# A change to a kernel

A Trainium2 kernel in raw Bass. Each change is traced through the code before it is run; then its result is given, and at the end why.

## The inputs

From the reference program:

~~~python
kernel_name = 'mk_seq_preln_d1_jaxref_r4_45c061'
~~~

The reference program's inputs, by name, type and shape:

~~~text
L0_attn_x: float32 [4, 512, 512]
L0_attn_Wq: float32 [512, 512]
L0_attn_Wk: float32 [512, 512]
L0_attn_Wv: float32 [512, 512]
L0_attn_Wo: float32 [512, 512]
L0_attn_Wg1: float32 [512, 32]
L0_attn_Wg2: float32 [32, 512]
L0_attn_norm_weight: float32 [512]
L0_ffn_gate_W_packed: int32 [4096, 256]
L0_ffn_gate_scales: float32 [4096, 16]
L0_ffn_up_W_packed: int32 [4096, 256]
L0_ffn_up_scales: float32 [4096, 16]
L0_ffn_down_W_packed: int32 [512, 2048]
L0_ffn_down_scales: float32 [512, 128]
~~~

## The kernel

This version passes the check below. Parts that the changes do not touch are left out, as marked.

~~~python
from contextlib import ExitStack
import numpy as np
import concourse.bass as bass
from concourse import mybir
from concourse.alu_op_type import AluOpType as ALU
ACT = mybir.ActivationFunctionType
F32 = mybir.dt.float32
F32R = mybir.dt.float32r
F16 = mybir.dt.float16
I32 = mybir.dt.int32
P = 128
BATCH, SEQ, EMBED = 4, 512, 512
HEADS, HD = 16, 32
MLP = 4096
KT = EMBED // P
CHUNKS = SEQ // P
TILES = BATCH * CHUNKS
QB = 4
BLK = 256
BLOCKS = MLP // BLK
UNITS = 3
TB = 512
TBS = TILES * P // TB
LN_EPS, RMS_EPS = 1e-5, 1e-6
GELU_C, GELU_A = 0.7978845608028654, 0.044715
RSQRT_SEED = 1597463007.0
GATE, UP, DOWN = range(UNITS)
def shape_constants():
    f = np.float32
    half = HD // 2
    theta = np.power(f(10000.0), f(-2.0) * np.arange(half, dtype=f) / f(HD)).astype(f)
    ang = np.arange(SEQ, dtype=f)[:, None] * theta[None, :]
    cos, sin = np.cos(ang.astype(np.float64)), np.sin(ang.astype(np.float64))
    rot = np.stack([np.concatenate([cos, cos], 1), np.concatenate([-sin, sin], 1)], 0) * 0.5
    rot = rot.reshape(2, CHUNKS, P, HD).transpose(2, 0, 1, 3).astype(f)
    lam = -(2.0 ** (-8.0 * (np.arange(HEADS) + 1.0) / HEADS)).astype(f).astype(np.float64)
    i = np.arange(P)
    diff = (i[None, :] - i[:, None]).astype(np.float64)
    mask = np.where(diff[None] >= 0, np.exp(lam[:, None, None] * np.maximum(diff[None], 0)), 0.0)
    mask = mask.reshape(KT, QB, P, P).transpose(2, 1, 0, 3).astype(f)
    decay_q = np.exp(lam[:, None] * (i[None, :] + 1.0)).reshape(KT, QB, P)
    decay_q = np.repeat(decay_q.transpose(1, 0, 2), HD, axis=0).astype(f)
    decay_k = np.exp(lam[None, :] * (P - 1.0 - i[:, None])).astype(f)
    lam_c = np.repeat(np.exp(lam * P).reshape(KT, QB).T, HD, axis=0).astype(f)
    c = np.ascontiguousarray
    return {"rot": c(rot), "mask": c(mask), "decay_q": c(decay_q), "decay_k": c(decay_k),
            "lam_c": c(lam_c), "ident": np.eye(P, dtype=f)}
def build(nc, x, wq, wk, wv, wo, wg1, wg2, norm_w, packed, scales,
          rot, mask, decay_q, decay_k, lam_c, ident, out):
    ctx = ExitStack()
    with ctx:
        def sb(name, shape, dt=F32, scope=ctx):
            return scope.enter_context(nc.sbuf_tensor(name, shape, dt))
        def sem(name):
            return ctx.enter_context(nc.semaphore(name))
        acc = sb("acc", [P, TILES, EMBED])
        idt = sb("idt", [P, P])
        pk = sb("pk", [P, UNITS, 512], I32)
        sc = sb("sc", [P, UNITS, 512])
# ... lines 60 to 67 left out
        nt_v = sb("nt_v", [P, 16])
        nt_t = sb("nt_t", [P, 16])
        bst = sb("bst", [P, 6])
        bst1 = sb("bst1", [P, TILES, 6])
        with ExitStack() as early:
            w_in = sb("w_in", [P, 3, KT * 512], F32, early)
        wh0 = sb("wh0", [P, UNITS, 1024], F32R)
        wl0 = sb("wl0", [P, UNITS, 1024], F32R)
        with ExitStack() as att_w:
            w_hi = [sb(f"w_hi{n}", [P, KT, 512], F32R, att_w) for n in range(4)]
            w_lo = [sb(f"w_lo{n}", [P, KT, 512], F32R, att_w) for n in range(4)]
        x1h = sb("x1h", [P, TBS, KT, TB], F32R)
        x1l = sb("x1l", [P, TBS, KT, TB], F32R)
        with ExitStack() as att:
            g1h = sb("g1h", [P, KT, P], F32R, att)
            g1l = sb("g1l", [P, KT, P], F32R, att)
            g2s = sb("g2s", [P, 512], F32R, att)
            nw = sb("nw", [P, KT], F32, att)
            rotT = sb("rotT", [P, 2, CHUNKS, HD], F32, att)
            maskT = sb("maskT", [P, QB, 512], F32, att)
            dqT = sb("dqT", [P, KT, P], F32, att)
            dkT = sb("dkT", [P, HEADS], F32, att)
            lamT = sb("lamT", [P, KT], F32, att)
            xn = sb("xn", [P, 512], F32, att)
            xth = sb("xth", [P, KT, P], F32R, att)
            xtl = sb("xtl", [P, KT, P], F32R, att)
            qa = sb("qa", [P, 2, 512], F32, att)
            rb = sb("rb", [P, 2, 512], F32, att)
            qr = sb("qr", [P, 2, 512], F32, att)
            g1_in = rb[:, 1, 0:KT * HD].rearrange("p (k d) -> p k d", k=KT)
            g2_in = rb[:, 0, :]
            kd = sb("kd", [P, 512], F32, att)
            qT = sb("qT", [P, KT, P], F32, att)
            kT = sb("kT", [P, KT, P], F32, att)
            qdT = sb("qdT", [P, KT, P], F32, att)
            g4 = sb("g4", [P, P], F32R, att)
            g4h = sb("g4h", [P, P], F32R, att)
            vs = sb("vs", [P, 2, 512], F32, att)
            tg = sb("tg", [P, 512], F32, att)
            pr = sb("pr", [P, QB, 512], F32, att)
            st = sb("st", [P, KT, P], F32, att)
            xg = sb("xg", [P, 512], F32, att)
            sq = sb("sq", [P, 512], F32, att)
            oth = sb("oth", [P, KT, P], F32R, att)
            otl = sb("otl", [P, KT, P], F32R, att)
            ms = sb("ms", [P, HEADS], F32, att)
            rr = sb("rr", [P, HEADS], F32, att)
        wh1 = sb("wh1", [P, UNITS, 1024], F32R)
        wl1 = sb("wl1", [P, UNITS, 1024], F32R)
        hx = [sb(f"hx{n}", [P, 512]) for n in range(2)]
        hh = [sb(f"hh{n}", [P, 512], F32R) for n in range(2)]
        hl = [sb(f"hl{n}", [P, 512], F32R) for n in range(2)]
        wh, wl = [wh0, wh1], [wl0, wl1]
        bank = [ctx.enter_context(nc.psum_tensor(f"bank{n}", [P, 512], F32)) for n in range(8)]
        BQ, BK, BS, BV, BO = bank[0], bank[1], bank[2:6], bank[6], bank[7]
        BG, BU, BY = bank[0:4:2], bank[1:4:2], bank[4:8]
        BX = [bank[n] for n in (1, 6, 1, 6, 5, 6, 5, 6, 5, 6, 7, 6, 4, 5, 6, 7)]
# ... lines 125 to 144 left out
        s_st0 = sem("s_st0")
        xn_done = sem("xn_done")
        xt_ps, xt_hi, xt_lo = sem("xt_ps"), sem("xt_hi"), sem("xt_lo")
        qk_ps, g1_ps, v_ps, gate_ps = sem("qk_ps"), sem("g1_ps"), sem("v_ps"), sem("gate_ps")
        g_hi, g_lo = sem("g_hi"), sem("g_lo")
        qk_tanh, qk_silu = sem("qk_tanh"), sem("qk_silu")
        v_sb, gate_tanh = sem("v_sb"), sem("gate_tanh")
        rope_a, rope_b, rope_c = sem("rope_a"), sem("rope_b"), sem("rope_c")
        kd_done = sem("kd_done")
        qkt_ps, qt_sb, kt_sb, qd_sb = sem("qkt_ps"), sem("qt_sb"), sem("kt_sb"), sem("qd_sb")
        score_ps, prob_sb = sem("score_ps"), sem("prob_sb")
        inter_ps, o_ps, kv_ps = sem("inter_ps"), sem("o_ps"), sem("kv_ps")
        st_scaled, st_done = sem("st_scaled"), sem("st_done")
        xg_done, sq_done, ms_done, on_done = (sem("xg_done"), sem("sq_done"), sem("ms_done"),
                                              sem("on_done"))
        ot_ps, ot_hi, ot_lo, wo_ps = sem("ot_ps"), sem("ot_hi"), sem("ot_lo"), sem("wo_ps")
        x1_done, x1_row, bn_done = sem("x1_done"), sem("x1_row"), sem("bn_done")
        bst_done, ln2_done = sem("bst_done"), sem("ln2_done")
        dq_bits, dq_f, dq_hi, dq_lo = sem("dq_bits"), sem("dq_f"), sem("dq_hi"), sem("dq_lo")
        n2_done = sem("n2_done")
        x1t_ps, x1t_hi, x1t_lo = sem("x1t_ps"), sem("x1t_hi"), sem("x1t_lo")
        g_ps = [sem(f"g_ps{n}") for n in range(2)]
        u_ps = [sem(f"u_ps{n}") for n in range(2)]
        h_sq = [sem(f"h_sq{n}") for n in range(2)]
        h_arg = [sem(f"h_arg{n}") for n in range(2)]
# ... lines 170 to 176 left out
        NT = 11
        def batches(eng, body, last_tile):
            for c in range(CHUNKS):
                body(0, c)
            with eng.Fori(1, BATCH - 1) as b:
                for c in range(CHUNKS):
                    body(b, c)
            for c in range(CHUNKS - 1):
                body(BATCH - 1, c)
            last_tile()
        def near_end(b, c, ahead):
            return isinstance(b, int) and b * CHUNKS + c + ahead >= TILES
        def at_start(b, c):
            return isinstance(b, int) and b == 0 and c == 0
        def kvs(b, c):
            return b * (CHUNKS - 1) + c
        block = ctx.enter_context(nc.Block())
        @block.sync
        def _(sp):
            xv = x.rearrange("b (c p) d -> p (b c) d", p=P)
            w_view = [w.rearrange("(k p) n -> p k n", p=P) for w in (wq, wk, wv, wo)]
            def load_x(b):
                sp.dma_start(acc[:, 4 * b:4 * b + 4, :], xv[:, 4 * b:4 * b + 4, :]
                             ).then_inc(s_x[b], 16)
            def load_w(n, slot):
                sp.dma_start(w_in[:, slot, :].rearrange("p (k n) -> p k n", k=KT),
                             w_view[n]).then_inc(s_w[n], 16)
            load_x(0)
            sp.dma_start(idt[:], ident).then_inc(s_id, 16)
            load_w(0, 0)
            load_w(1, 1)
# ... lines 208 to 222 left out
            def load_unit(q, u):
                sp.dma_start(pk[:, u, :], packed[bass.ds(q * UNITS + u, 1), :, :]
                             .rearrange("a p w -> p (a w)")).then_inc(s_unit[u], 16)
                src = scales[bass.ds(q * UNITS + u, 1), :, :].rearrange("a r w -> (a r) w")
                sp.dma_start(sc[:, u, :], src.unsqueeze(1).broadcast_to([8, 16, 512])
                             ).then_inc(s_unit[u], 16)
            for u in range(UNITS):
                load_unit(0, u)
            with sp.Fori(1, BLOCKS) as q:
                for u in range(UNITS):
                    sp.wait_ge(dq_f, q * UNITS - UNITS + u + 1)
                    load_unit(q, u)
            ov = out.rearrange("b (c p) d -> p (b c) d", p=P)
            for tb in range(TBS):
                for j in range(4):
                    sp.wait_ge(y_add, 4 * (TBS * (BLOCKS - 1) + tb) + j + 1)
                    sp.dma_start(ov[:, 4 * tb + j, :], acc[:, 4 * tb + j, :]
                                 ).then_inc(s_out, 16)
            sp.wait_ge(s_out, 16 * TILES)
        @block.scalar
        def _(act):
            A = nc.scalar.activation
            def weight_hi(n, slot):
                act.wait_ge(s_w[n], 16)
                A(w_hi[n][:], w_in[:, slot, :].rearrange("p (k n) -> p k n", k=KT),
                  ACT.Copy).then_inc(s_whi, 1)
            def norm1(t, ln):
                act.wait_ge(s_r1, ln)
                act.wait_ge(xt_ps, t)
                A(xn[:], acc[:, bass.ds(t, 1), :].rearrange("p a d -> p (a d)"), ACT.Identity,
                  bias=nm1[:, bass.ds(t, 1)], scale=r1[:, bass.ds(t, 1)]).then_inc(xn_done, 1)
            def xt_hi_(t):
                act.wait_ge(xt_ps, t + 1)
                act.wait_ge(v_ps, t)
                A(xth[:], BV[:].rearrange("p (k t) -> p k t", k=KT), ACT.Copy).then_inc(xt_hi, 1)
            def gate_low(t):
                act.wait_ge(g1_ps, t + 1)
                act.wait_ge(gate_ps, t)
                A(g4h[64:128, :], BS[3][64:128, 0:P], ACT.Copy)
                A(g4[0:64, :], BS[3][0:64, 0:P], ACT.Copy).then_inc(g_hi, 1)
            def tanh_qk(t):
                act.wait_ge(qk_ps, t + 1)
                act.wait_ge(qk_silu, t)
                if not (isinstance(t, int) and t == 0):
                    act.wait_ge(rope_c, t)
                A(qa[:, 0, :], BQ[:], ACT.Tanh, scale=0.5)
                A(qa[:, 1, :], BK[:], ACT.Tanh, scale=0.5).then_inc(qk_tanh, 1)
            def v_copy(t, par):
                act.wait_ge(v_ps, t + 1)
                if not (isinstance(t, int) and t < 2):
                    act.wait_ge(o_ps, t - 1)
                A(vs[:, par, :], BV[:], ACT.Copy).then_inc(v_sb, 1)
            def tanh_gate(t):
                act.wait_ge(gate_ps, t + 1)
                act.wait_ge(xg_done, t)
                A(tg[:], BS[3][:], ACT.Tanh, scale=0.5).then_inc(gate_tanh, 1)
            def square(t):
                act.wait_ge(xg_done, t + 1)
                act.wait_ge(ot_ps, t)
                A(sq[:], xg[:], ACT.Square).then_inc(sq_done, 1)
            def ot_hi_(t):
                act.wait_ge(ot_ps, t + 1)
                act.wait_ge(wo_ps, t)
                A(oth[:], BO[:].rearrange("p (k t) -> p k t", k=KT), ACT.Copy).then_inc(ot_hi, 1)
            def unit_hi(k, u, par):
                act.wait_ge(dq_f, k + 1)
                A(wh[par][:, bass.ds(u, 1), :].rearrange("p a w -> p (a w)"),
                  wf[:].rearrange("p a w -> p (a w)"), ACT.Copy).then_inc(dq_hi, 1)
            weight_hi(0, 0)
            norm1(0, 1)
# ... lines 293 to 297 left out
            A(g1h[:].rearrange("p k (r d) -> p k r d", r=4),
              g1_in.unsqueeze(2).broadcast_to([P, KT, 4, HD]), ACT.Copy).then_inc(s_ghi, 1)
            for r in range(4):
                A(g2s[32 * r:32 * r + 32, :], g2_in[32 * r:32 * r + 32, :],
                  ACT.Copy).then_inc(s_ghi, 1)
            tanh_qk(0)
            gate_low(0)
            v_copy(0, 0)
            xt_hi_(1)
            norm1(2, 1)
            tanh_gate(0)
            act.wait_ge(s_wob, 1)
            A(w_hi[3][:], w_in[:, 0, :].rearrange("p (k n) -> p k n", k=KT),
              ACT.Copy).then_inc(s_whi, 1)
            def tile(b, c):
                t = CHUNKS * b + c
                act.wait_ge(qkt_ps, t + 1)
                act.wait_ge(score_ps, QB * t)
                A(qT[:], BS[0][:].rearrange("p (k t) -> p k t", k=KT), ACT.Copy).then_inc(qt_sb, 1)
                A(kT[:], BS[1][:].rearrange("p (k t) -> p k t", k=KT), ACT.Copy).then_inc(kt_sb, 1)
                if not at_start(b, c):
                    square(t - 1)
                if c == 3 and not near_end(b, c, 1):
                    unit_hi(b, b, 0)
                if not near_end(b, c, 1):
                    tanh_qk(t + 1)
                    gate_low(t + 1)
                if not at_start(b, c):
                    ot_hi_(t - 1)
                if not near_end(b, c, 1):
                    v_copy(t + 1, (c + 1) % 2)
                if not near_end(b, c, 2):
                    xt_hi_(t + 2)
                if not near_end(b, c, 3):
                    ahead = (c + 3) // CHUNKS + 1
                    norm1(t + 3, b + ahead)
                if not near_end(b, c, 1):
                    tanh_gate(t + 1)
            def x1t_hi_(t):
                act.wait_ge(x1t_ps, t + 1)
                A(x1h[:, t // 4, :, P * (t % 4):P * (t % 4) + P],
                  BX[t][:].rearrange("p (k t) -> p k t", k=KT), ACT.Copy).then_inc(x1t_hi, 1)
            def last_tile():
                t = TILES - 1
                act.wait_ge(qkt_ps, t + 1)
                act.wait_ge(score_ps, QB * t)
                A(qT[:], BS[0][:].rearrange("p (k t) -> p k t", k=KT), ACT.Copy).then_inc(qt_sb, 1)
                A(kT[:], BS[1][:].rearrange("p (k t) -> p k t", k=KT), ACT.Copy).then_inc(kt_sb, 1)
                square(t - 1)
                x1t_hi_(0)
                x1t_hi_(1)
                ot_hi_(t - 1)
                x1t_hi_(2)
                x1t_hi_(3)
                square(t)
                x1t_hi_(4)
                x1t_hi_(5)
            batches(act, tile, last_tile)
            def step(q, par_q, tb):
                s = TBS * q + tb
                at = s if isinstance(s, int) else None
                for par in range(2):
                    act.wait_ge(g_ps[par], s + 1)
                    act.wait_ge(h_lo[par], s)
                    A(hx[par][:], BG[par][:], ACT.Square).then_inc(h_sq[par], 1)
                    act.wait_ge(h_arg[par], s + 1)
                    A(hx[par][:], hx[par][:], ACT.Tanh, scale=GELU_C * GELU_A
                      ).then_inc(h_tanh[par], 1)
                    if at == 0 and par == 0:
                        ot_hi_(TILES - 1)
                    if par == 1 and tb >= 1 and not (isinstance(q, int) and q == BLOCKS - 1) and at != 1:
                        unit_hi(UNITS * (q + 1) + tb - 1, tb - 1, 1 - par_q)
                    act.wait_ge(h_prod[par], s + 1)
                    act.wait_ge(y_ps[par], s)
                    A(hh[par][:], hx[par][:], ACT.Copy).then_inc(h_hi[par], 1)
                    if at == 0 and par == 0:
                        x1t_hi_(6)
                        x1t_hi_(7)
# ... lines 376 to 384 left out
        def _(dve):
            V = nc.vector
            def newton(steps, v, n, r, base, scale, eps):
                vv, tt = nt_v[:, 0:n], nt_t[:, 0:n]
                k = [0]
                def done(ins):
                    k[0] += 1
                    ins.then_inc(steps, 1)
                    dve.wait_ge(steps, base + k[0])
                done(V.tensor_scalar(vv, v, scale, eps, ALU.mult, ALU.add))
# ... lines 395 to 403 left out
            def stats(b):
                dve.wait_ge(s_x[b], 16)
                for t in range(CHUNKS * b, CHUNKS * b + CHUNKS):
                    V.bn_stats(bst1[:, t, :], acc[:, t, :]).then_inc(s_bn1, 1)
            def stats_r(b):
                rows = slice(CHUNKS * b, CHUNKS * b + CHUNKS)
                for t in range(CHUNKS * b, CHUNKS * b + CHUNKS):
                    dve.wait_ge(s_bn1, t + 1)
                    V.bn_aggr(ln1[:, t, :], bst1[:, t, :]).then_inc(s_ln1, 1)
                dve.wait_ge(s_ln1, CHUNKS * b + CHUNKS)
                newton(s_ntl, ln1[:, rows, 1], CHUNKS, r1[:, rows], NT * b, 1.0, LN_EPS)
                V.scalar_tensor_tensor(out=nm1[:, rows], in0=ln1[:, rows, 0], scalar=-1.0,
                                       in1=r1[:, rows], op0=ALU.mult, op1=ALU.mult
                                       ).then_inc(s_r1, 1)
            def weight_lo(n, slot, his):
                dve.wait_ge(s_whi, his)
                V.tensor_tensor(w_lo[n][:], w_in[:, slot, :].rearrange("p (k n) -> p k n", k=KT),
                                w_hi[n][:].bitcast(F32), ALU.subtract).then_inc(s_wlo, 1)
            def xt_lo_(t):
                dve.wait_ge(xt_hi, t + 1)
                V.tensor_tensor(xtl[:], BV[:].rearrange("p (k t) -> p k t", k=KT),
                                xth[:].bitcast(F32), ALU.subtract).then_inc(xt_lo, 1)
            def gate_low(t):
                dve.wait_ge(g_hi, t + 1)
                V.tensor_tensor(g4[64:128, :], BS[3][64:128, 0:P], g4h[64:128, :].bitcast(F32),
                                ALU.subtract).then_inc(g_lo, 1)
            def silu_qk(t):
                dve.wait_ge(qk_tanh, t + 1)
                V.scalar_tensor_tensor(out=qa[:, 0, :], in0=qa[:, 0, :], scalar=1.0, in1=BQ[:],
                                       op0=ALU.add, op1=ALU.mult)
                V.scalar_tensor_tensor(out=qa[:, 1, :], in0=qa[:, 1, :], scalar=1.0, in1=BK[:],
                                       op0=ALU.add, op1=ALU.mult).then_inc(qk_silu, 1)
            def gated(t):
                dve.wait_ge(o_ps, t + 1)
                dve.wait_ge(gate_tanh, t + 1)
                dve.wait_ge(on_done, t)
                V.scalar_tensor_tensor(out=xg[:], in0=tg[:], scalar=1.0, in1=BO[:],
                                       op0=ALU.add, op1=ALU.mult).then_inc(xg_done, 1)
            def normed(t):
                dve.wait_ge(sq_done, t + 1)
                V.tensor_reduce(ms[:], sq[:].rearrange("p (h d) -> p h d", d=HD),
                                mybir.AxisListType.X, ALU.add).then_inc(ms_done, 1)
                dve.wait_ge(ms_done, t + 1)
                newton(s_nt, ms[:], HEADS, rr[:], NT * t, 1.0 / HD, 4 * RMS_EPS)
                V.tensor_tensor(sq[:].rearrange("p (h d) -> p h d", d=HD),
                                xg[:].rearrange("p (h d) -> p h d", d=HD),
                                rr[:].unsqueeze(2).broadcast_to([P, HEADS, HD]),
                                ALU.mult).then_inc(on_done, 1)
            def ot_lo_(t):
                dve.wait_ge(ot_hi, t + 1)
                V.tensor_tensor(otl[:], BO[:].rearrange("p (k t) -> p k t", k=KT),
                                oth[:].bitcast(F32), ALU.subtract).then_inc(ot_lo, 1)
            def add_x1(t):
                dve.wait_ge(wo_ps, t + 1)
                row = acc[:, bass.ds(t, 1), :].rearrange("p a d -> p (a d)")
                wo = BS[2] if isinstance(t, int) and t == TILES - 1 else BQ
                V.tensor_tensor(sq[:], row, wo[:], ALU.add).then_inc(x1_done, 1)
                dve.wait_ge(x1_done, t + 1)
                V.bn_stats(bst[:], sq[:]).then_inc(bn_done, 1)
                V.tensor_scalar(row, sq[:], 1.0, None, ALU.mult).then_inc(x1_row, 1)
                dve.wait_ge(bn_done, t + 1)
                V.tensor_scalar(bst1[:, bass.ds(t, 1), :].rearrange("p a d -> p (a d)"), bst[:],
                                1.0, None, ALU.mult).then_inc(bst_done, 1)
# ... lines 467 to 483 left out
            def unit_scale(k, u):
                dve.wait_ge(dq_bits, 5 * k + 5)
                dve.wait_ge(dq_lo, k)
                s = sc[:, bass.ds(u, 1), :].rearrange("p a w -> p w a")
                V.scalar_tensor_tensor(out=wf[:].rearrange("p a w -> p w a"),
                                       in0=nib[:].bitcast(F16).rearrange("p (w a) -> p w a", a=2),
                                       scalar=16384.0, in1=s.broadcast_to([P, 512, 2]),
                                       op0=ALU.mult, op1=ALU.mult).then_inc(dq_f, 1)
# ... lines 492 to 504 left out
            def rope_of(b, c, t, ct):
                flat = "p a (h d) -> p (a h) d"
                dve.wait_ge(qk_silu, t + 1)
                dve.wait_ge(qkt_ps, t)
                if b is not None:
                    dve.wait_ge(kd_done, kvs(b, min(c + 1, CHUNKS - 1)))
                V.tensor_tensor(qr[:].rearrange(flat, d=HD), qa[:].rearrange(flat, d=HD),
                                rotT[:, 0, ct, :].unsqueeze(1).broadcast_to([P, 2 * HEADS, HD]),
                                ALU.mult).then_inc(rope_a, 1)
# ... lines 514 to 523 left out
            for r in (1, 3):
                V.tensor_tensor(g2s[32 * r:32 * r + 32, :], g2_in[32 * r:32 * r + 32, :],
                                g2s[32 * r:32 * r + 32, :].bitcast(F32),
                                ALU.subtract).then_inc(s_glo, 1)
            V.memset(st[:], 0.0).then_inc(s_st0, 1)
            silu_qk(0)
            gate_low(0)
# ... lines 531 to 535 left out
            for k in range(KT):
                ins = V.tensor_scalar(w_in[:, 0, 512 * k:512 * k + 512],
                                      w_in[:, 0, 512 * k:512 * k + 512], nw[:, k:k + 1], None,
                                      ALU.mult)
            ins.then_inc(s_wob, 1)
            stats(1)
            stats_r(1)
            def tile(b, c):
                t = CHUNKS * b + c
                if not at_start(b, c):
                    gated(t - 1)
                dve.wait_ge(qt_sb, t + 1)
                dve.wait_ge(o_ps, t)
                V.tensor_tensor(qdT[:], BS[0][:].rearrange("p (k t) -> p k t", k=KT), dqT[:],
                                ALU.mult).then_inc(qd_sb, 1)
                if not at_start(b, c):
                    normed(t - 1)
                if not near_end(b, c, 1):
                    gate_low(t + 1)
                    silu_qk(t + 1)
                if not at_start(b, c):
                    ot_lo_(t - 1)
                else:
                    weight_lo(3, 0, 4)
                if not near_end(b, c, 1):
                    rope_of(b, c, t + 1, (c + 1) % CHUNKS)
                for r in range(QB):
                    dve.wait_ge(score_ps, QB * t + r + 1)
                    V.tensor_tensor(pr[:, r, :], BS[r][:], maskT[:, r, :],
                                    ALU.mult).then_inc(prob_sb, 1)
                if not near_end(b, c, 2):
                    xt_lo_(t + 2)
                if not at_start(b, c):
                    add_x1(t - 1)
                if c < CHUNKS - 1:
                    dve.wait_ge(kv_ps, kvs(b, c) + 1)
                    if c:
                        dve.wait_ge(st_scaled, b * (CHUNKS - 2) + c)
                    else:
                        dve.wait_ge(inter_ps, b * (CHUNKS - 1))
                    for r in range(QB):
                        rows, cols = slice(32 * r, 32 * r + 32), slice(32 * r, 32 * r + 32)
                        kv = BK[rows, :].rearrange("p (g n) -> p g n", g=KT)[:, :, cols]
                        if c:
                            ins = V.tensor_tensor(st[rows, :, cols], st[rows, :, cols], kv, ALU.add)
                        else:
                            ins = V.tensor_copy(st[rows, :, cols], kv)
                    ins.then_inc(st_done, 1)
                if isinstance(b, int) and b == 0:
                    if c in (0, 3):
                        stats({0: 2, 3: 3}[c])
                    if c in (1, 3):
                        stats_r({1: 2, 3: 3}[c])
                if c == 2 and not near_end(b, c, 4):
                    unit_bits(b, b, [32] * UNITS)
                    unit_scale(b, b)
                if isinstance(b, int) and b == BATCH - 1 and c == 1:
                    stats2(0)
            def x1t_lo_(t):
                dve.wait_ge(x1t_hi, t + 1)
                cols = slice(P * (t % 4), P * (t % 4) + P)
                V.tensor_tensor(x1l[:, t // 4, :, cols],
                                BX[t][:].rearrange("p (k t) -> p k t", k=KT),
                                x1h[:, t // 4, :, cols].bitcast(F32), ALU.subtract
                                ).then_inc(x1t_lo, 1)
            def last_tile():
                t = TILES - 1
                gated(t - 1)
                dve.wait_ge(qt_sb, t + 1)
                dve.wait_ge(o_ps, t)
                V.tensor_tensor(qdT[:], BS[0][:].rearrange("p (k t) -> p k t", k=KT), dqT[:],
                                ALU.mult).then_inc(qd_sb, 1)
                normed(t - 1)
                x1t_lo_(0)
                x1t_lo_(1)
                for r in range(QB):
                    dve.wait_ge(score_ps, QB * t + r + 1)
                    V.tensor_tensor(pr[:, r, :], BS[r][:], maskT[:, r, :],
                                    ALU.mult).then_inc(prob_sb, 1)
                    if r == 0:
                        ot_lo_(t - 1)
                x1t_lo_(2)
                x1t_lo_(3)
                add_x1(t - 1)
                gated(t)
                x1t_lo_(4)
                x1t_lo_(5)
                normed(t)
            batches(dve, tile, last_tile)
            def add_y(s, tb):
                dve.wait_ge(y_ps[1], s + 1)
                for j in range(4):
                    row = acc[:, 4 * tb + j, :]
                    V.tensor_tensor(row, row, BY[j][:], ALU.add).then_inc(y_add, 1)
            def step(q, par_q, tb):
                s = TBS * q + tb
                at = s if isinstance(s, int) else None
                dequant = tb >= 1 and not (isinstance(q, int) and q == BLOCKS - 1)
                k = UNITS * (q + 1) + tb - 1
                for par in range(2):
                    dve.wait_ge(h_sq[par], s + 1)
                    V.scalar_tensor_tensor(out=hx[par][:], in0=hx[par][:], scalar=1.0 / GELU_A,
                                           in1=BG[par][:], op0=ALU.add, op1=ALU.mult
                                           ).then_inc(h_arg[par], 1)
                    if par == 0 and dequant:
                        unit_bits(k, tb - 1, [32 * (q + 2) if n == tb - 1 else 0
                                              for n in range(UNITS)])
                    if par == 1 and dequant and at != 1:
                        if tb == 1:
                            dve.wait_ge(y_ps[1], s - 1)
# ... lines 646 to 652 left out
                    V.scalar_tensor_tensor(out=hx[par][:], in0=hx[par][:], scalar=0.5,
                                           in1=BU[par][:], op0=ALU.mult, op1=ALU.mult
                                           ).then_inc(h_prod[par], 1)
                    if par == 0 and not (isinstance(s, int) and s == 0):
                        add_y(s - 1, (tb - 1) % TBS)
                    if at == 0 and par == 0:
# ... lines 659 to 679 left out
        def _(pool):
            def rope_b_(t, c):
# ... lines 682 to 684 left out
                for s in range(2):
                    ins = nc.gpsimd.tensor_tensor(
# ... lines 687 to 689 left out
                        .broadcast_to([P, 2 * HEADS, HD // 2]), ALU.mult)
                ins.then_inc(rope_b, 1)
                pool.wait_ge(rope_a, t + 1)
                pool.wait_ge(rope_b, t + 1)
                nc.gpsimd.tensor_tensor(qr[:], qr[:], rb[:], ALU.add).then_inc(rope_c, 1)
            def decay_k_(b, c, t):
                pool.wait_ge(rope_c, t + 1)
                pool.wait_ge(kv_ps, kvs(b, c))
                nc.gpsimd.tensor_tensor(kd[:].rearrange("p (h d) -> p h d", d=HD),
                                        qr[:, 1, :].rearrange("p (h d) -> p h d", d=HD),
                                        dkT[:].unsqueeze(2).broadcast_to([P, HEADS, HD]),
                                        ALU.mult).then_inc(kd_done, 1)
            def unit_lo(k, u, par):
                pool.wait_ge(dq_hi, k + 1)
                nc.gpsimd.tensor_tensor(
                    wl[par][:, bass.ds(u, 1), :].rearrange("p a w -> p (a w)"),
                    wf[:].rearrange("p a w -> p (a w)"),
                    wh[par][:, bass.ds(u, 1), :].rearrange("p a w -> p (a w)").bitcast(F32),
                    ALU.subtract).then_inc(dq_lo, 1)
# ... lines 709 to 715 left out
            def tile(b, c):
                t = CHUNKS * b + c
                if c == 3 and not near_end(b, c, 1):
                    unit_lo(b, b, 0)
                if not near_end(b, c, 1):
                    rope_b_(t + 1, (c + 1) % CHUNKS)
                    if c == CHUNKS - 1:
                        decay_k_(b + 1, 0, t + 1)
                    elif c + 1 < CHUNKS - 1:
                        decay_k_(b, c + 1, t + 1)
                if 1 <= c < CHUNKS - 1:
                    pool.wait_ge(inter_ps, kvs(b, c))
                    pool.wait_ge(st_done, kvs(b, c))
                    nc.gpsimd.tensor_tensor(st[:], st[:], lamT[:].unsqueeze(2)
                                            .broadcast_to([P, KT, P]), ALU.mult
                                            ).then_inc(st_scaled, 1)
            def norm2(t):
                if t >= 2:
                    pool.wait_ge(x1t_ps, t - 1)
                pool.wait_ge(s_r2, 1 if t < TILES - CHUNKS else 2)
                nc.gpsimd.tensor_scalar(
                    wf[:, t % 2, :].rearrange("p (j n m) -> p j n m", j=2, n=2),
                    acc[:, t, :].rearrange("p (j m n) -> p j n m", j=2, n=2),
                    r2[:, t:t + 1], nm2[:, t:t + 1], ALU.mult, ALU.add).then_inc(n2_done, 1)
            def last_tile():
                pool.wait_ge(dq_lo, UNITS)
                for t in range(TILES):
                    norm2(t)
            batches(pool, tile, last_tile)
            def step(q, par_q, tb):
                if tb >= 1 and not (isinstance(q, int) and q == BLOCKS - 1):
                    unit_lo(UNITS * (q + 1) + tb - 1, tb - 1, 1 - par_q)
            pairs(pool, step)
        @block.tensor
        def _(pe):
            def split3(dst, ws, xs, start, stop):
                (w_h, w_l), (x_h, x_l) = ws, xs
                pe.matmul(dst, w_h, x_h, start=start, stop=False)
                pe.matmul(dst, w_h, x_l, start=False, stop=False)
                return pe.matmul(dst, w_l, x_h, start=False, stop=stop)
            def project(dst, n):
                for k in range(KT):
                    ins = split3(dst[:], (xth[:, k, :], xtl[:, k, :]),
                                 (w_hi[n][:, k, :], w_lo[n][:, k, :]), k == 0, k == KT - 1)
                return ins
            def transposes(dst, src):
                for k in range(KT):
                    ins = pe.transpose(dst[:, P * k:P * k + P], src[:, P * k:P * k + P], idt[:])
                return ins
            def x_transpose(t):
                pe.wait_ge(xn_done, t + 1)
                pe.wait_ge(v_sb, t)
                transposes(BV, xn).then_inc(xt_ps, 1)
            def qk_transpose(t):
                pe.wait_ge(rope_c, t + 1)
                transposes(BS[0], qr[:, 0, :])
                transposes(BS[1], qr[:, 1, :]).then_inc(qkt_ps, 1)
            def q_ready(t):
                pe.wait_ge(xt_hi, t + 1)
                pe.wait_ge(xt_lo, t + 1)
                pe.wait_ge(qk_silu, t)
                if not (isinstance(t, int) and t < 3):
                    pe.wait_ge(x1_done, t - 2)
            def q_part(k):
                split3(BQ[:], (xth[:, k, :], xtl[:, k, :]), (w_hi[0][:, k, :], w_lo[0][:, k, :]),
                       k == 0, k == KT - 1)
            def k_project(t):
                pe.wait_ge(qk_silu, t)
                if isinstance(t, int) and t == 0:
                    pe.wait_ge(s_wlo, 2)
                project(BK, 1).then_inc(qk_ps, 1)
            def gate1(t):
                pe.wait_ge(gate_tanh, t)
                for k in range(KT):
                    ins = split3(BS[3][:, 0:P], (g1h[:, k, :], g1l[:, k, :]),
                                 (xth[:, k, :], xtl[:, k, :]), k == 0, k == KT - 1)
                ins.then_inc(g1_ps, 1)
            def v_project(t):
                project(BV, 2).then_inc(v_ps, 1)
            def gate2(t):
                pe.wait_ge(g_lo, t + 1)
                pe.wait_ge(prob_sb, QB * t)
                pe.matmul(BS[3][:], g4[:], g2s[:], start=True, stop=True).then_inc(gate_ps, 1)
            def o_transpose(t):
                pe.wait_ge(on_done, t + 1)
                transposes(BO, sq).then_inc(ot_ps, 1)
            def o_ready(t):
                pe.wait_ge(ot_lo, t + 1)
                if not (isinstance(t, int) and t == 0):
                    pe.wait_ge(x1_done, t)
            def o_part(k, dst=BQ):
                ins = split3(dst[:], (oth[:, k, :], otl[:, k, :]),
                             (w_hi[3][:, k, :], w_lo[3][:, k, :]), k == 0, k == KT - 1)
                if k == KT - 1:
                    ins.then_inc(wo_ps, 1)
            def scores(g):
                for r in range(QB):
                    ins = pe.matmul(BS[r][:, P * g:P * g + P], kT[32 * r:32 * r + 32, g, :],
                                    qT[32 * r:32 * r + 32, g, :], start=True, stop=True)
                    if g == KT - 1:
                        ins.then_inc(score_ps, 1)
            def inter():
                for g in range(KT):
                    ins = pe.matmul(BO[:, P * g:P * g + P], qdT[:, g, :], st[:, g, :],
                                    start=(g == 0), stop=False, skip_group_check=True)
                ins.then_inc(inter_ps, 1)
            def intra(t, c, q_between):
                for r in range(QB):
                    pe.wait_ge(prob_sb, QB * t + r + 1)
                    for g in range(KT):
                        h = QB * g + r
                        ins = pe.matmul(BO[:, HD * h:HD * h + HD], pr[:, r, P * g:P * g + P],
                                        vs[:, c % 2, HD * h:HD * h + HD],
                                        start=(c == 0 and r == 0 and g == 0),
                                        stop=(r == QB - 1 and g == KT - 1), skip_group_check=True)
                    if r == QB - 1:
                        ins.then_inc(o_ps, 1)
                    if q_between and r == 0:
                        q_ready(t + 2)
                    if q_between:
                        q_part(r)
            def x1_transpose(t, bank_read):
                pe.wait_ge(n2_done, t + 1)
                if bank_read:
                    pe.wait_ge(x1t_lo, bank_read)
                transposes(BX[t], wf[:, t % 2, :]).then_inc(x1t_ps, 1)
            pe.wait_ge(s_id, 16)
            x_transpose(0)
            pe.wait_ge(s_wlo, 1)
            q_ready(0)
            for k in range(KT):
                q_part(k)
            k_project(0)
            pe.wait_ge(s_glo, 3)
            gate1(0)
            pe.wait_ge(s_vlo, 1)
            v_project(0)
            x_transpose(1)
            gate2(0)
            q_ready(1)
            for k in range(KT):
                q_part(k)
            def tile(b, c):
                t = CHUNKS * b + c
                if not at_start(b, c):
                    qk_transpose(t)
                if not at_start(b, c):
                    pe.wait_ge(st_done, kvs(b, c))
                if not near_end(b, c, 1):
                    k_project(t + 1)
                    if at_start(b, c):
                        qk_transpose(t)
                    gate1(t + 1)
                    v_project(t + 1)
                if not at_start(b, c):
                    o_transpose(t - 1)
                pe.wait_ge(qt_sb, t + 1)
                pe.wait_ge(kt_sb, t + 1)
                pe.wait_ge(qd_sb, t + 1)
                if not near_end(b, c, 1):
                    pe.wait_ge(g_lo, t + 2)
                else:
                    pe.wait_ge(gate_tanh, t + 1)
                scores(0)
                scores(1)
                if not near_end(b, c, 2):
                    x_transpose(t + 2)
                if not near_end(b, c, 1):
                    pe.wait_ge(qk_silu, t + 2)
                if not at_start(b, c):
                    if isinstance(b, int) and b == 0 and c == 1:
                        pe.wait_ge(s_wlo, 3)
                    o_ready(t - 1)
                    o_part(0)
                scores(2)
                if not at_start(b, c):
                    o_part(1)
                scores(3)
                if not at_start(b, c):
                    o_part(2)
                    o_part(3)
                pe.wait_ge(v_sb, t + 1)
                if c < CHUNKS - 1:
                    pe.wait_ge(kd_done, kvs(b, c) + 1)
                    for g in range(KT):
                        ins = pe.matmul(BK[:, P * g:P * g + P], kd[:, P * g:P * g + P],
                                        vs[:, c % 2, P * g:P * g + P], start=True, stop=True)
                    ins.then_inc(kv_ps, 1)
                if c:
                    pe.wait_ge(st_done, kvs(b, c))
                    inter()
                intra(t, c, not near_end(b, c, 2))
                if not near_end(b, c, 1):
                    gate2(t + 1)
            def last_tile():
                t, c = TILES - 1, CHUNKS - 1
                qk_transpose(t)
                pe.wait_ge(st_done, kvs(BATCH - 1, c))
                x1_transpose(0, 0)
                pe.wait_ge(v_sb, t + 1)
                x1_transpose(1, 0)
                pe.wait_ge(kt_sb, t + 1)
                pe.wait_ge(qd_sb, t + 1)
                pe.wait_ge(gate_tanh, t + 1)
                for g in range(KT):
                    scores(g)
                o_transpose(t - 1)
                x1_transpose(2, 1)
                o_ready(t - 1)
                for k in range(KT):
                    o_part(k)
                x1_transpose(3, 2)
                inter()
                intra(t, c, False)
            batches(pe, tile, last_tile)
            def gate_up(q, par_q, tb, par):
                s = TBS * q + tb
                pe.wait_ge(h_prod[par], s)
                for u, dst, done in ((GATE, BG[par], g_ps[par]), (UP, BU[par], u_ps[par])):
                    for k in range(KT):
                        cols = slice(512 * (k % 2) + 256 * (k // 2) + P * par,
                                     512 * (k % 2) + 256 * (k // 2) + P * par + P)
                        ins = split3(dst[:], (wh[par_q][:, u, cols], wl[par_q][:, u, cols]),
                                     (x1h[:, tb, k, :], x1l[:, tb, k, :]), k == 0, k == KT - 1)
                    ins.then_inc(done, 1)
            def down(s, par_q, par):
                pe.wait_ge(h_hi[par], s + 1)
                pe.wait_ge(h_lo[par], s + 1)
                if par == 0:
                    pe.wait_ge(y_add, 4 * s)
                for j in range(4):
                    if isinstance(s, int) and s == 0 and par == 0 and j == 1:
                        pe.wait_ge(x1t_lo, 12)
                    ins = split3(BY[j][:], (hh[par][:, P * j:P * j + P], hl[par][:, P * j:P * j + P]),
                                 (wh[par_q][:, DOWN, 512 * par:512 * par + 512],
                                  wl[par_q][:, DOWN, 512 * par:512 * par + 512]),
                                 par == 0, par == 1)
                ins.then_inc(y_ps[par], 1)
            def step(q, par_q, tb):
                s = TBS * q + tb
                at = s if isinstance(s, int) else None
                if isinstance(q, int) and q == 0:
                    pe.wait_ge(x1t_lo, 4 * (tb + 1))
                if tb == 0:
# ... lines 960 to 972 left out
                if at == 0:
# ... lines 974 to 976 left out
                    for k in range(KT):
                        o_part(k, BS[2])
                    x1_transpose(10, 0)
                    x1_transpose(11, 10)
# ... lines 981 to 987 left out
            pairs(pe, step)
            down(TBS * BLOCKS - 1, 1, 1)
def pairs(eng, step):
    def pair(n):
        for par_q in range(2):
            for tb in range(TBS):
                step(2 * n + par_q, par_q, tb)
    pair(0)
    with eng.Fori(1, BLOCKS // 2 - 1) as n:
        pair(n)
    pair(BLOCKS // 2 - 1)
def lay_out(inputs):
    def wide(w, last):
        return w.reshape(BLOCKS, P, 2, 2, last).transpose(0, 4, 3, 2, 1).reshape(BLOCKS, last, 512)
# ... lines 1002 to 1012 left out
def kernel(**inputs):
    import concourse.bacc as bacc
    from concourse.bass_utils import run_bass_kernel_spmd
    arrays = {n: np.ascontiguousarray(a)
              for n, a in lay_out({n: np.asarray(a) for n, a in inputs.items()}).items()}
    nc = bacc.Bacc("TRN2", target_bir_lowering=False, num_devices=1)
    args = {n: nc.dram_tensor(n + "_dram", a.shape, mybir.dt.from_np(a.dtype),
                              kind="ExternalInput").ap() for n, a in arrays.items()}
    out = nc.dram_tensor("out_dram", (BATCH, SEQ, EMBED), F32, kind="ExternalOutput").ap()
    build(nc, out=out, **args)
    r = run_bass_kernel_spmd(nc, [{n + "_dram": a for n, a in arrays.items()}], core_ids=[0])
    return r.results[0]["out_dram"]
~~~

## The check

Each version is built for the chip and then run in the instruction-level simulator with its race detector on. The run must end, and the outputs must be finite and agree with the reference within bounds. A version can fail by a data race, a semaphore race, a deadlock, NaN or inf, wrong values, a read of memory that it has not written, or a refusal by the build. The simulator fills memory that was never written with NaN and refuses most reads of bytes that still belong to an earlier tile. The race detector takes semaphore waits and drains, with what follows from them, as order. Queue order serves between TensorE's matmuls and transposes, except in the row-tile case below; on another engine it does not order a compute instruction's write after an earlier compute instruction's read, whatever the distance. It also counts as data races, when nothing orders them, two engines on one PSUM bank and 32-partition quadrant, reads included; two matmuls from different row tiles of one tiling mode into one bank and quadrant; and two Pool instructions in which different Q7 cores both read or both write the same 16 partitions, the cores being counted from each operand's start partition. A wait on an engine's compute instruction covers its earlier compute instructions. Most reads of SBUF or PSUM bytes last written under another tensor's name are refused, padding included.

## Change 1, to the kernel above

~~~diff
--- before.py
+++ after.py
@@ -77,7 +77,10 @@
             w_hi = [sb(f"w_hi{n}", [P, KT, 512], F32R, att_w) for n in range(4)]
             w_lo = [sb(f"w_lo{n}", [P, KT, 512], F32R, att_w) for n in range(4)]
         x1h = sb("x1h", [P, TBS, KT, TB], F32R)
-        x1l = sb("x1l", [P, TBS, KT, TB], F32R)
+        x1l = [sb(f"x1l{n}", [P, KT, TB], F32R) for n in range(TBS - 1)]
+        with ExitStack() as att_o:
+            ots = sb("ots", [P, KT, P], F32, att_o)
+        x1l.append(sb(f"x1l{TBS - 1}", [P, KT, TB], F32R))
         with ExitStack() as att:
             g1h = sb("g1h", [P, KT, P], F32R, att)
             g1l = sb("g1l", [P, KT, P], F32R, att)
@@ -154,6 +157,7 @@
         qkt_ps, qt_sb, kt_sb, qd_sb = sem("qkt_ps"), sem("qt_sb"), sem("kt_sb"), sem("qd_sb")
         score_ps, prob_sb = sem("score_ps"), sem("prob_sb")
         inter_ps, o_ps, kv_ps = sem("inter_ps"), sem("o_ps"), sem("kv_ps")
+        oT_sb, ob_ps = sem("oT_sb"), sem("ob_ps")
         st_scaled, st_done = sem("st_scaled"), sem("st_done")
         xg_done, sq_done, ms_done, on_done = (sem("xg_done"), sem("sq_done"), sem("ms_done"),
                                               sem("on_done"))
@@ -276,6 +280,10 @@
                 act.wait_ge(gate_ps, t + 1)
                 act.wait_ge(xg_done, t)
                 A(tg[:], BS[3][:], ACT.Tanh, scale=0.5).then_inc(gate_tanh, 1)
+            def ot_copy(t):
+                act.wait_ge(o_ps, t + 1)
+                act.wait_ge(ob_ps, t)
+                A(ots[:], BO[:].rearrange("p (k t) -> p k t", k=KT), ACT.Copy).then_inc(oT_sb, 1)
             def square(t):
                 act.wait_ge(xg_done, t + 1)
                 act.wait_ge(ot_ps, t)
@@ -311,6 +319,8 @@
               ACT.Copy).then_inc(s_whi, 1)
             def tile(b, c):
                 t = CHUNKS * b + c
+                if not at_start(b, c):
+                    ot_copy(t - 1)
                 act.wait_ge(qkt_ps, t + 1)
                 act.wait_ge(score_ps, QB * t)
                 A(qT[:], BS[0][:].rearrange("p (k t) -> p k t", k=KT), ACT.Copy).then_inc(qt_sb, 1)
@@ -339,6 +349,7 @@
                   BX[t][:].rearrange("p (k t) -> p k t", k=KT), ACT.Copy).then_inc(x1t_hi, 1)
             def last_tile():
                 t = TILES - 1
+                ot_copy(t - 1)
                 act.wait_ge(qkt_ps, t + 1)
                 act.wait_ge(score_ps, QB * t)
                 A(qT[:], BS[0][:].rearrange("p (k t) -> p k t", k=KT), ACT.Copy).then_inc(qt_sb, 1)
@@ -349,6 +360,7 @@
                 ot_hi_(t - 1)
                 x1t_hi_(2)
                 x1t_hi_(3)
+                ot_copy(t)
                 square(t)
                 x1t_hi_(4)
                 x1t_hi_(5)
@@ -434,10 +446,10 @@
                 V.scalar_tensor_tensor(out=qa[:, 1, :], in0=qa[:, 1, :], scalar=1.0, in1=BK[:],
                                        op0=ALU.add, op1=ALU.mult).then_inc(qk_silu, 1)
             def gated(t):
-                dve.wait_ge(o_ps, t + 1)
+                dve.wait_ge(ob_ps, t + 1)
                 dve.wait_ge(gate_tanh, t + 1)
                 dve.wait_ge(on_done, t)
-                V.scalar_tensor_tensor(out=xg[:], in0=tg[:], scalar=1.0, in1=BO[:],
+                V.scalar_tensor_tensor(out=xg[:], in0=tg[:], scalar=1.0, in1=BS[2][:],
                                        op0=ALU.add, op1=ALU.mult).then_inc(xg_done, 1)
             def normed(t):
                 dve.wait_ge(sq_done, t + 1)
@@ -594,7 +606,7 @@
             def x1t_lo_(t):
                 dve.wait_ge(x1t_hi, t + 1)
                 cols = slice(P * (t % 4), P * (t % 4) + P)
-                V.tensor_tensor(x1l[:, t // 4, :, cols],
+                V.tensor_tensor(x1l[t // 4][:, :, cols],
                                 BX[t][:].rearrange("p (k t) -> p k t", k=KT),
                                 x1h[:, t // 4, :, cols].bitcast(F32), ALU.subtract
                                 ).then_inc(x1t_lo, 1)
@@ -816,24 +828,29 @@
                         ins.then_inc(score_ps, 1)
             def inter():
                 for g in range(KT):
-                    ins = pe.matmul(BO[:, P * g:P * g + P], qdT[:, g, :], st[:, g, :],
+                    ins = pe.matmul(BO[:, P * g:P * g + P], st[:, g, :], qdT[:, g, :],
                                     start=(g == 0), stop=False, skip_group_check=True)
                 ins.then_inc(inter_ps, 1)
-            def intra(t, c, q_between):
-                for r in range(QB):
-                    pe.wait_ge(prob_sb, QB * t + r + 1)
-                    for g in range(KT):
+            def intra(t, c, q_before):
+                if q_before:
+                    q_ready(t + 2)
+                    for k in range(KT):
+                        q_part(k)
+                pe.wait_ge(prob_sb, QB * t + QB)
+                for g in range(KT):
+                    for r in range(QB):
                         h = QB * g + r
-                        ins = pe.matmul(BO[:, HD * h:HD * h + HD], pr[:, r, P * g:P * g + P],
+                        ins = pe.matmul(BO[HD * r:HD * r + HD, P * g:P * g + P],
                                         vs[:, c % 2, HD * h:HD * h + HD],
-                                        start=(c == 0 and r == 0 and g == 0),
-                                        stop=(r == QB - 1 and g == KT - 1), skip_group_check=True)
-                    if r == QB - 1:
-                        ins.then_inc(o_ps, 1)
-                    if q_between and r == 0:
-                        q_ready(t + 2)
-                    if q_between:
-                        q_part(r)
+                                        pr[:, r, P * g:P * g + P],
+                                        start=(c == 0 and g == 0), stop=(g == KT - 1),
+                                        skip_group_check=True)
+                ins.then_inc(o_ps, 1)
+            def o_back(t):
+                pe.wait_ge(oT_sb, t + 1)
+                for k in range(KT):
+                    ins = pe.transpose(BS[2][:, P * k:P * k + P], ots[:, k, :], idt[:])
+                ins.then_inc(ob_ps, 1)
             def x1_transpose(t, bank_read):
                 pe.wait_ge(n2_done, t + 1)
                 if bank_read:
@@ -859,6 +876,7 @@
                 t = CHUNKS * b + c
                 if not at_start(b, c):
                     qk_transpose(t)
+                    o_back(t - 1)
                 if not at_start(b, c):
                     pe.wait_ge(st_done, kvs(b, c))
                 if not near_end(b, c, 1):
@@ -872,6 +890,8 @@
                 pe.wait_ge(qt_sb, t + 1)
                 pe.wait_ge(kt_sb, t + 1)
                 pe.wait_ge(qd_sb, t + 1)
+                if not at_start(b, c):
+                    pe.wait_ge(xg_done, t)
                 if not near_end(b, c, 1):
                     pe.wait_ge(g_lo, t + 2)
                 else:
@@ -910,6 +930,7 @@
             def last_tile():
                 t, c = TILES - 1, CHUNKS - 1
                 qk_transpose(t)
+                o_back(t - 1)
                 pe.wait_ge(st_done, kvs(BATCH - 1, c))
                 x1_transpose(0, 0)
                 pe.wait_ge(v_sb, t + 1)
@@ -917,6 +938,7 @@
                 pe.wait_ge(kt_sb, t + 1)
                 pe.wait_ge(qd_sb, t + 1)
                 pe.wait_ge(gate_tanh, t + 1)
+                pe.wait_ge(xg_done, t)
                 for g in range(KT):
                     scores(g)
                 o_transpose(t - 1)
@@ -927,6 +949,7 @@
                 x1_transpose(3, 2)
                 inter()
                 intra(t, c, False)
+                o_back(t)
             batches(pe, tile, last_tile)
             def gate_up(q, par_q, tb, par):
                 s = TBS * q + tb
@@ -936,7 +959,7 @@
                         cols = slice(512 * (k % 2) + 256 * (k // 2) + P * par,
                                      512 * (k % 2) + 256 * (k // 2) + P * par + P)
                         ins = split3(dst[:], (wh[par_q][:, u, cols], wl[par_q][:, u, cols]),
-                                     (x1h[:, tb, k, :], x1l[:, tb, k, :]), k == 0, k == KT - 1)
+                                     (x1h[:, tb, k, :], x1l[tb][:, k, :]), k == 0, k == KT - 1)
                     ins.then_inc(done, 1)
             def down(s, par_q, par):
                 pe.wait_ge(h_hi[par], s + 1)
~~~

### Trace

1. The hunks in order.
   - Allocation: `x1l` becomes four [P, KT, TB] tensors. `ots` (2 KiB per partition) is opened and closed just before `x1l3`.
   - Semaphores: new `oT_sb` and `ob_ps`.
   - ACT: new `ot_copy(t)` reads BO (bank 7), writes `ots`, waits on `o_ps` and `ob_ps`, and increments `oT_sb`.
   - ACT calls: `ot_copy(t - 1)` at the start of `tile` (except tile 0) and of `last_tile`; `ot_copy(t)` before `square(t)` in `last_tile`.
   - DVE: `gated` waits on `ob_ps` instead of `o_ps`, and reads BS[2] (bank 4) instead of BO. `x1t_lo_` writes `x1l[t // 4]`.
   - PE `inter`: operands swapped. `intra`: g is now outside r, output is BO[32r:32r+32, 128g:128g+128], and the q parts run before one `prob_sb` wait. New `o_back(t)`: `ots` to BS[2], incrementing `ob_ps`.
   - PE calls: `o_back(t - 1)` after `qk_transpose(t)`, a wait `xg_done, t` before scores, and the same in `last_tile` with `o_back(t)` at its end. `gate_up` reads `x1l[tb]`.

2. Arithmetic of the transposed output. A matmul gives lhsT.T @ rhs. `inter` now yields st.T @ qdT, with v-dim on partitions and query on columns. `intra` yields vs(32 columns).T @ pr, a [32, 128] block at partitions 32r. Partition 32r+d, column 128g+i is therefore head 4g+r, dim d, query i. `o_back` transposes chunk k=g to BS[2][i, 128g+32r+d], which is h*32+d, the order that `tg` has. The values agree.

3. Accumulation bits. Does the new order of starts clear a partial sum? For c=0, `start=(c == 0 and g == 0)` occurs once per r, and each r has its own quadrant. By the Trainium skill's PSUM page a first matmul clears its bank on the quadrants it writes, so r=1 does not disturb r=0. Later g find clear bits and overwrite. For c>0, `inter` clears at g=0 over all four quadrants, fills each column, and `intra` adds. All these matmuls have K=128, hence row tile 0, so no two row tiles meet. This closes.

4. Legality. The outputs start at partitions 0, 32, 64 and 96 and hold 128 fp32 columns. `ots` and `idt` are both F32, 128 by 128 per transpose. ACT reads PSUM and writes SBUF. DVE's `gated` has one PSUM input, BS[2], beside `tg` in SBUF. Nothing here is illegal.

5. Tile 0 on PE after the reorder of `intra`. `q_ready(2)` needs `xt_hi` 3, `xt_lo` 3 and `qk_silu` 2. ACT's `xt_hi_(2)` follows `v_copy(1, 1)` in tile 0. DVE's `xt_lo_(2)` follows the four prob instructions, which need only the scores already issued. PE's `x_transpose(2)` lies before, after `scores(1)`. So `intra(0)` is reached with its inputs available, `prob_sb` 4 arrives, `o_ps` becomes 1, and `gate2(1)` follows with `gate_ps` 2.

6. The new chain for t=0: who can produce `oT_sb` 1? Only `ot_copy(0)`, issued by ACT at the start of tile 1 (`if not at_start(b, c): ot_copy(t - 1)`). What does ACT issue just before it? The last line of tile 0 is `tanh_gate(t + 1)`, that is `tanh_gate(1)`. Its waits are `act.wait_ge(gate_ps, t + 1)` = 2, met by step 5, and `act.wait_ge(xg_done, t)` = 1.

7. Who raises `xg_done` to 1? Only `gated(0)`, at the start of DVE's tile 1. Its first wait was `o_ps, 1`; it is now `dve.wait_ge(ob_ps, t + 1)` = 1. `ob_ps` rises only in `o_back`. `o_back(0)` is in PE's tile 1, after `qk_transpose(1)`, and begins with `pe.wait_ge(oT_sb, t + 1)` = 1.

8. The ring is: ACT at `tanh_gate(1)` waits for `xg_done` 1; DVE at `gated(0)` waits for `ob_ps` 1; PE at `o_back(0)` waits for `oT_sb` 1; that increment belongs to `ot_copy(0)`, behind `tanh_gate(1)` in ACT's own stream. Can ACT pass the blocked wait? The Trainium skill's TensorE page gives ScalarE a strict FIFO queue, and the wait itself stands earlier in the program. No other increment of `oT_sb`, `ob_ps` or `xg_done` appears in the diff or the printed code, and the two new semaphores cannot occur in the unchanged lines left out. In the version before, `gated(0)` needed only `o_ps` 1 and `gate_tanh` 1, so the same `xg_done` wait was met. The ring is certain, on every schedule.

9. The storage of `ots`, in case of an earlier fault. `w_hi` and `w_lo` take 8 tensors of 8 KiB; `x1h` (32 KiB) re-uses the bytes of `w_hi`. `x1l0..2` take those of `w_lo[0..2]`, so `ots` would land at offset 56 KiB, on the first 2 KiB of `w_lo[3]`, exactly `w_lo[3][:, 0, :]`. That weight is live: `weight_lo(3, 0, 4)` writes it in DVE's tile 0, and `o_part(0)` reads it in PE's tile 1. Reading it after `ot_copy(0)` would be a read of bytes last written as `ots`. But `ots` is first written by `ot_copy(0)`, which never issues, and `o_part(0)` lies behind the blocked `o_back(0)`. This second fault is real, though later.

10. Races before the stall. Are tile 0's changed accesses ordered? BQ is rewritten by `q_part` after `qk_silu` 2, which covers DVE's reads of tile 1's BQ. BO in tile 0 is written by `intra(0)` only, and nothing reads it before the stall. BS[2] gets no new access in tile 0: `o_back` stands after the blocked wait. No earlier unordered pair appears.

11. Remaining places. `last_tile` has `ot_copy(t)` after `x1t_hi_(3)`, and PE's `x1_transpose(3, 2)` precedes `intra`, so that part alone would not lock. `x1t_lo_(12)` on `x1l3` would follow `gated(15)`, hence `ob_ps` 16. `x1l[tb][:, k, :]` keeps the old shape.

12. Weighing: the overlap of `ots` with `w_lo[3]` would be met in tile 1, but the three-engine wait ring stands in front of it and holds on every schedule. The forecast is a hang, with ACT stopped at `tanh_gate(1)`, DVE at `gated(0)` and PE at `o_back(0)`.

Verdict before the run: it deadlocks (chance of passing: 2 in 100).

### Result

The version deadlocked.

~~~text
DeadlockException: Deadlock detected!
simulate(): machine quiescent with 14 timeline(s) still parked — deadlock:
  Core 0: DVE waits for PE, PE waits for ACT, ACT waits for DVE.
  The program has branches, so an instruction said to be still to come may never run.
  Core 0: DVE is stuck at I-1311 (EventSemaphore, just before kernel.py:452): ob_ps (Sem157) is 0 and must be >= 1. PE I-3867 (Matmult, kernel.py:852) would add 1, but comes 3 instructions after I-3864, where PE is stuck; 11 more instructions would add to it.
  Core 0: PE is stuck at I-3864 (Matmult, kernel.py:852): oT_sb (Sem156) is 0 and must be >= 1. ACT I-233 (Activation, kernel.py:286) would add 1, but comes 2 instructions after I-230, where ACT is stuck; 11 more instructions would add to it.
  Core 0: ACT is stuck at I-230 (Activation, kernel.py:282): xg_done (Sem160) is 0 and must be >= 1. DVE I-1312 (TensorScalarPtr, kernel.py:452) would add 1, but comes 1 instruction after I-1311, where DVE is stuck; 11 more instructions would add to it.
  Core 0: PL is stuck at I-3394 (Even
~~~

## Trying a fix

Step 8 names this ring: ACT at I-230 wants `xg_done` 1, DVE at I-1311 `ob_ps` 1, PE at I-3864 `oT_sb` 1; the PL line is cut. Each `ot_copy(t)` must precede `tanh_gate(t + 1)`. Step 9's live `w_lo[3]` needs other storage for `ots`; `xg` is free then.

~~~diff
--- before.py
+++ after.py
@@ -78,8 +78,5 @@
             w_lo = [sb(f"w_lo{n}", [P, KT, 512], F32R, att_w) for n in range(4)]
         x1h = sb("x1h", [P, TBS, KT, TB], F32R)
-        x1l = [sb(f"x1l{n}", [P, KT, TB], F32R) for n in range(TBS - 1)]
-        with ExitStack() as att_o:
-            ots = sb("ots", [P, KT, P], F32, att_o)
-        x1l.append(sb(f"x1l{TBS - 1}", [P, KT, TB], F32R))
+        x1l = [sb(f"x1l{n}", [P, KT, TB], F32R) for n in range(TBS)]
         with ExitStack() as att:
             g1h = sb("g1h", [P, KT, P], F32R, att)
@@ -284,5 +281,5 @@
                 act.wait_ge(o_ps, t + 1)
                 act.wait_ge(ob_ps, t)
-                A(ots[:], BO[:].rearrange("p (k t) -> p k t", k=KT), ACT.Copy).then_inc(oT_sb, 1)
+                A(xg[:], BO[:], ACT.Copy).then_inc(oT_sb, 1)
             def square(t):
                 act.wait_ge(xg_done, t + 1)
@@ -320,6 +317,4 @@
             def tile(b, c):
                 t = CHUNKS * b + c
-                if not at_start(b, c):
-                    ot_copy(t - 1)
                 act.wait_ge(qkt_ps, t + 1)
                 act.wait_ge(score_ps, QB * t)
@@ -342,4 +337,5 @@
                     ahead = (c + 3) // CHUNKS + 1
                     norm1(t + 3, b + ahead)
+                ot_copy(t)
                 if not near_end(b, c, 1):
                     tanh_gate(t + 1)
@@ -350,5 +346,4 @@
             def last_tile():
                 t = TILES - 1
-                ot_copy(t - 1)
                 act.wait_ge(qkt_ps, t + 1)
                 act.wait_ge(score_ps, QB * t)
@@ -849,7 +844,5 @@
             def o_back(t):
                 pe.wait_ge(oT_sb, t + 1)
-                for k in range(KT):
-                    ins = pe.transpose(BS[2][:, P * k:P * k + P], ots[:, k, :], idt[:])
-                ins.then_inc(ob_ps, 1)
+                transposes(BS[2], xg).then_inc(ob_ps, 1)
             def x1_transpose(t, bank_read):
                 pe.wait_ge(n2_done, t + 1)
~~~

`ot_copy(t)` now needs only `intra(t)` and `o_back(t - 1)`, both ahead of PE's tile t+1, so the ring opens. Sharing `xg` adds no space: its old readers end before `on_done` t, which PE awaits before `intra(t)`, and `gated(t)` overwrites it only after `ob_ps` t+1. The calls still number 16, tile 15 staying in `last_tile`. The remaining risk is the never-executed column-tiled `intra` and the left-out waits around `last_tile`; it looks small. Chance of passing: 86 in 100.

The patched version passed the check.

The pass confirms the order and the `xg` storage together; neither was tried alone, and the patched version was not run on a chip. The patch removes the ring, and with `ots` the overlap that step 9 counts, and keeps the transposed output. Given up: the separate buffer; ACT's next `qT` and `kT` copies also stay behind `gated(t)`. "never-executed column-tiled `intra`" is false: `intra(0)` ran before the stall.

## Why change 1 failed

The rule is that an engine meets its waits in program order, so it must issue the producer of a result before any wait of its own that needs that result, directly or through other engines. Before the change, `gated` waited on `o_ps`, which PE raises at the end of `intra` without any later ACT instruction, so `tanh_gate(t + 1)` could wait for it at the end of a tile.

A chip would hang too: the waits are the program's own semaphores, and the Trainium skill's page on hangs names unsatisfiable semaphore waits as a cause (not run).

The trace in hindsight. Steps 6 to 8 decided it and hold. Step 9's offset recounts as 32 KiB of `x1h` plus 3 times 8 KiB, but it assumes that freed bytes are reused in order, and no run met that fault: the stall came first, and the patched version has no `ots`. Step 11's placing of `x1t_lo_(12)` rests on left-out lines. The first run ended before any output; the patched version's pass bears out the transposed arithmetic and the accumulation of steps 2 and 3.

To carry over. When a change routes a result through another engine, list what that engine issues before its new instruction, and check that no wait there needs, directly or through other engines, the very result that is being routed.
